# A change to a kernel

A Trainium2 kernel in Tile. Each change is traced through the code before it is run; then its result is given, and at the end why.

## The inputs

From the reference program:

~~~python
kernel_name = 'mk_adaln_attn_ffn_d2_seqx_r4_903e4a'
~~~

The reference program's inputs, by name, type and shape:

~~~text
x: float32 [8, 512, 256]
cond_1024: float32 [8, 256]
L0_cond_weight: float32 [1, 256, 256, 1]
L0_attn_adj_rows: int32 [32768]
L0_attn_adj_cols: int32 [32768]
L0_attn_adj_vals: float32 [32768]
L0_attn_wq: float32 [256, 64]
L0_attn_wk: float32 [256, 64]
L0_attn_wv_w: float32 [256, 256]
L0_attn_wv_b: float32 [256]
L0_attn_qkv_w: float32 [256, 1536]
L0_attn_out_w: float32 [512, 256]
L0_attn_out_b: float32 [256]
L0_attn_conv_w: float32 [8, 1, 33, 1]
L0_cond2_Wx: float32 [256, 1024]
L0_cond2_Wh: float32 [256, 1024]
L0_cond2_b: float32 [1024]
L0_ffn_Wq: float32 [256, 1024]
L0_ffn_bq: float32 [1024]
L0_ffn_Wk: float32 [256, 1024]
L0_ffn_bk: float32 [1024]
L0_ffn_Wv: float32 [256, 1024]
L0_ffn_bv: float32 [1024]
L0_ffn_Wr: float32 [256, 16]
L0_ffn_br: float32 [16]
L0_ffn_Wo: float32 [256, 256]
L0_ffn_bo: float32 [256]
L1_cond_base_up: float32 [256, 256]
L1_cond_base_down: float32 [256, 256]
L1_cond_ln_gamma: float32 [256]
L1_cond_ln_beta: float32 [256]
L1_cond_W1: float32 [256, 256]
L1_cond_bias1: float32 [256]
L1_cond_W2: float32 [256, 8192]
L1_cond_bias2: float32 [8192]
L1_attn_norm_weight: float32 [256]
L1_attn_w_qkv: float32 [3072, 256]
L1_attn_w_out: float32 [256, 1024]
L1_attn_persist_mem: float32 [16, 4, 64]
L1_cond2_Wx: float32 [256, 256]
L1_cond2_Wh: float32 [256, 256]
L1_cond2_b: float32 [256]
L1_ffn_gate_w: float32 [256, 16]
L1_ffn_gate_b: float32 [16]
L1_ffn_shared_wg: float32 [256, 128]
L1_ffn_shared_wu: float32 [256, 128]
L1_ffn_shared_wd: float32 [128, 256]
L1_ffn_experts_wg: float32 [16, 256, 128]
L1_ffn_experts_wu: float32 [16, 256, 128]
L1_ffn_experts_wd: float32 [16, 128, 256]
~~~

## The kernel

This version passes the check below. Parts that the changes do not touch are left out, as marked.

~~~python
from contextlib import ExitStack
from itertools import islice
import numpy as np
import concourse.bass as bass
import concourse.tile as tile
from concourse import mybir
from concourse.masks import make_causal_mask, make_identity
F32 = mybir.dt.float32
I32 = mybir.dt.int32
U32 = mybir.dt.uint32
AF = mybir.ActivationFunctionType
ALU = mybir.AluOpType
# ... lines 13 to 15 left out
P = 128
B = 8
S = 512
D = 256
E = 32768
NEG = -1.0e30
GT = 16
ORDERED = {mybir.EngineType.PE, mybir.EngineType.DVE, mybir.EngineType.Activation}
class State:
    def __init__(self, tc, inp, es):
# ... lines 26 to 28 left out
        self.ident = c.tile([P, P], F32, name="ident")
# ... lines 30 to 40 left out
        self.xT = c.tile([P, 2, B, S], F32, name="xT")
        with tc.tile_pool(name="c_ps", bufs=1, space=PSUM) as ps:
            pt = ps.tile([P, 2, B], F32, name="pt")
# ... lines 44 to 46 left out
            ph = ps.tile([P, 2, B], F32, name="ph")
# ... lines 48 to 50 left out
    def pool(self, es, name, bufs=1, space=None):
# ... lines 52 to 54 left out
def bcast_rows(ap, parts, dims, offset=0):
# ... lines 56 to 72 left out
def nystrom(K, early, denseT, xgT):
    nc, inp = K.nc, K.inp
    ident, ones = K.ident, K.ones
    mm = nc.tensor.matmul
    H, PR, M = 8, 4, 64
    with ExitStack() as es:
        npool = K.pool(es, "n")
        big = K.pool(es, "n_big", 7)
        sp = K.pool(es, "n_s", 2)
# ... lines 82 to 104 left out
        for pr in range(PR):
# ... lines 106 to 114 left out
        for pr in range(PR):
# ... lines 116 to 151 left out
        X = npool.tile([P, PR, M], F32, name="X")
# ... lines 153 to 157 left out
        ZT = zp.tile([P, PR, M], F32, name="ZT", tag="ZT")
        nc.vector.tensor_scalar(Z, XT, rs, None, ALU.mult)
        nc.vector.tensor_scalar(ZT, X, rs, None, ALU.mult)
        for it in range(6):
            py = pairs(XT, Z, "py")
            pyt = pairs(Z, XT, "pyt")
            T = zp.tile([P, PR, M], F32, name="T", tag="T")
# ... lines 165 to 167 left out
            for n in (1, 2):
                px = pairs(YT, T, "px")
                T = zp.tile([P, PR, M], F32, name="T", tag="T")
# ... lines 171 to 174 left out
            ZT = zp.tile([P, PR, M], F32, name="ZT", tag="ZT")
# ... lines 176 to 179 left out
        for pr in range(PR):
# ... lines 181 to 192 left out
        for pr in range(PR):
# ... lines 194 to 236 left out
        pw = pairs(ZT, kv, "pw")
# ... lines 238 to 240 left out
        for pr in range(PR):
# ... lines 242 to 253 left out
        for dc in range(2):
            pg = ps.tile([P, S], F32, name="pg", tag="mm")
# ... lines 256 to 258 left out
def modulated(K, pool, dr, denseT):
    nc, inp = K.nc, K.inp
    ident, xT = K.ident, K.xT
    mm = nc.tensor.matmul
    with ExitStack() as es:
        tp = K.pool(es, "a_wt")
        ep = K.pool(es, "a_e", 8)
        sp = K.pool(es, "a_w", 3)
# ... lines 267 to 277 left out
        for b in range(B):
            for dc in range(2):
                pt = ps.tile([P, 2, 2, P], F32, name="pt", tag="mm")
# ... lines 281 to 301 left out
        for b in range(B):
# ... lines 303 to 307 left out
            for dc in range(2):
                pd = ps.tile([P, 2, D], F32, name="pd", tag="mm")
# ... lines 310 to 321 left out
class Edges:
    G = 8
    NE = E // P
    NG = NE // G
    def __init__(self, K, es, dr):
        nc, inp = K.nc, K.inp
        self.K = K
        NE = self.NE
# ... lines 330 to 334 left out
        with K.tc.tile_pool(name="x_i", bufs=1) as ip, K.tc.tile_pool(name="x_ps", bufs=1, space=PSUM) as ps:
# ... lines 336 to 347 left out
    def indices(self, ip, ps):
        K, nc, inp, NE = self.K, self.K.nc, self.K.inp, self.NE
# ... lines 350 to 360 left out
        pt = ps.tile([P, 2, P], F32, name="pct")
# ... lines 362 to 370 left out
    def sums(self, enc0, es, alpha):
        K, G, NG = self.K, self.G, self.NG
        nc, mm = K.nc, K.nc.tensor.matmul
# ... lines 374 to 376 left out
        rp = K.pool(es, "x_r", 8)
        sp = K.pool(es, "x_s", 2)
# ... lines 379 to 397 left out
        for g in range(NG + 2):
# ... lines 399 to 407 left out
            if g > 1:
                for j in range(HG):
                    for h in range(2):
# ... lines 411 to 413 left out
                        rows.append((j, h, t))
            if g + 1 < NG:
                picks(g + 1)
            if 0 < g <= NG:
                p = pt_.tile([P, HG, P], F32, name="pt", tag="pt")
                t = ks.pop(g - 1)
                for j in range(HG):
                    nc.tensor.transpose(p[:, j, :], t[:, j * P : (j + 1) * P], K.ident)
                kg[g - 1] = sp.tile([P, HG, P], F32, name="kg", tag="kg")
                nc.scalar.copy(kg[g - 1], p)
            for j, h, t in rows:
                mm(U[64 * h : 64 * h + 64, :], kg[g - 2][:, j, 64 * h : 64 * h + 64], t, start=(g == 2 and j == 0), stop=(g == NG + 1 and j == HG - 1))
            kg.pop(g - 2, None)
# ... lines 427 to 434 left out
        pr = pk.tile([P, S], F32, name="pr", tag="pk")
        mm(pr, K.ones, qu, start=True, stop=True)
        nmA = wp.tile([P, 1], F32, name="nmA")
        smA = wp.tile([P, 1], F32, name="smA")
        nc.vector.tensor_reduce(nmA, pr, AX.X, ALU.max, negate=True)
        nc.scalar.activation(alpha, pr, AF.Exp, bias=nmA, accum_out=smA)
        nc.vector.reciprocal(smA, smA)
        nc.vector.tensor_scalar(alpha, alpha, smA, 0.5, ALU.mult, ALU.mult)
def l0_attention(K, es, states):
    nc, tc, inp = K.nc, K.tc, K.inp
    xT = K.xT
    mm = nc.tensor.matmul
# ... lines 447 to 452 left out
    def gating(gp, pp):
        TT, STT = nc.vector.tensor_tensor, nc.vector.scalar_tensor_tensor
        for t in range(0, S, GT):
            ts = slice(t, t + GT)
            d, x = denseT[:, :, :, ts], xT[:, :, :, ts]
# ... lines 458 to 481 left out
    with ExitStack() as e1:
# ... lines 483 to 485 left out
        with tc.tile_pool(name="n_pre", bufs=1) as pool:
# ... lines 487 to 490 left out
        with ExitStack() as e2:
            enc0 = K.pool(e2, "a_wv").tile([P, 2, S], F32, name="enc0")
            nc.vector.tensor_tensor(enc0, denseT[:, :, 0, :], xgT, ALU.add)
            with tc.manual_schedule(engines=ORDERED):
                for g, _ in enumerate(edges.sums(enc0, e2, alpha)):
# ... lines 496 to 499 left out
    for _ in range(5):
# ... lines 501 to 509 left out
def lstm(K, hT, rest, weights, extra, pp):
    nc, inp = K.nc, K.inp
    ident, xT = K.ident, K.xT
    mm = nc.tensor.matmul
    TT = nc.vector.tensor_tensor
    XB = GT
    RB = 8
    with ExitStack() as es:
        wp = K.pool(es, "l_w")
        sp = K.pool(es, "l_s", 3)
        rp = K.pool(es, "l_r", 2)
# ... lines 521 to 524 left out
        pick = ident.rearrange("p (b t) -> p t b", b=B)
# ... lines 526 to 529 left out
        X = sp.tile([P, 4, 2, B], F32, name="X", tag="X")
        nc.vector.memset(X[:, 3], 0.0)
        def project(t0, pools=(psx,)):
            xw = xp.tile([P, 1024], F32, name="xw", tag="xw")
            xc = xp.tile([P, 2, P], F32, name="xc", tag="xc")
            for k in range(2):
                nc.gpsimd.tensor_copy(xc[:, k].rearrange("p (b t) -> p b t", b=B), xT[:, k, :, t0 : t0 + XB])
            yield xw
            for n in range(4):
                c = slice(n * 256, n * 256 + 256)
                px = pools[n % len(pools)].tile([P, S], F32, name="px", tag=("px", "pv")[n % len(pools)])[:, 0:256]
                for k in range(2):
                    mm(px, xc[:, k], wx[:, k, c], start=(k == 0), stop=(k == 1))
                    if k == 1:
                        nc.vector.tensor_tensor(xw[:, c], px, bias[:, c], ALU.add)
# ... lines 545 to 547 left out
        def seed(t, xw):
            for dst, lo, hi in parts(t):
                for j in range(4):
                    mm(dst[32 * j : 32 * j + B], pick[:, t % XB, :], xw[:, j * 256 + lo : j * 256 + hi], start=True, stop=False)
        proj = project(0, (psx, pp))
        xw = next(proj)
        for _ in proj:
# ... lines 555 to 558 left out
        seed(0, xw)
        next(rest)
        E = mybir.EngineType
        es.enter_context(K.tc.manual_schedule(engines={E.PE, E.Activation, E.DVE}))
        for t in range(S):
            if t % RB == 0:
                last = ring
                ring = rp.tile([P, RB, 2, B], F32, name="ring", tag="ring")
# ... lines 567 to 571 left out
            if t + 1 < S:
                if t % XB == XB - 1:
                    xw = nxt
                seed(t + 1, xw)
            G = sp.tile([P, 4, 2, 32], F32, name="G", tag="G")
            nc.vector.transpose(G[:, 0:2].rearrange("p g k b -> p (g k b)"), pgi[t % 2].rearrange("p g n -> p (g n)"))
            nc.scalar.activation(X[:, 0:2], G[:, 0:2, :, 0:B], AF.Sigmoid)
            to = sp.tile([P, 2, B], F32, name="to", tag="to", bufs=2)
            for g, ps, th, f in ((2, pgg[t % 2], X[:, 2], AF.Tanh), (3, pgo[t % 2], to, AF.Sigmoid)):
                nc.vector.transpose(G[:, g].rearrange("p k b -> p (k b)"), ps)
                nc.scalar.activation(th, G[:, g, :, 0:B], f)
            pr = sp.tile([P, 2, 2, B], F32, name="pr", tag="pr")
            TT(pr, X[:, 0:2], X[:, 2:4], ALU.mult)
            X = sp.tile([P, 4, 2, B], F32, name="X", tag="X")
            TT(X[:, 3], pr[:, 0], pr[:, 1], ALU.add)
            th = sp.tile([P, 2, B], F32, name="th", tag="th")
            nc.scalar.activation(th, X[:, 3], AF.Tanh)
            TT(ring[:, t % RB], to, th, ALU.mult)
            at = t % XB
            if at < 7 or at == XB - 1:
# ... lines 592 to 594 left out
            if at == 6 and t - 6 + XB < S:
                proj = project(t - 6 + XB)
# ... lines 597 to 599 left out
            if t % RB == RB - 1:
                nc.vector.tensor_reduce(K.hpart[:, t // RB], ring.rearrange("p t k b -> p k b t"), AX.X, ALU.add)
                nc.scalar.copy(hT[:, :, :, t - RB + 1 : t + 1], ring.rearrange("p t k b -> p k b t"))
        for _ in extra:
            pass
def in_turn(soft, heads, more):
    soft, heads = iter(soft), iter(heads)
    def give():
        while more:
            if next(more[0], more) is not more:
                return
            more.pop(0)
# ... lines 612 to 624 left out
def routed_heads(K, hT, T):
    nc, inp = K.nc, K.inp
    ident, ones, xT = K.ident, K.ones, K.xT
    mm = nc.tensor.matmul
    NH, NA = 16, 4
    with ExitStack() as es:
# ... lines 631 to 635 left out
        sp = K.pool(es, "f_s", 4)
# ... lines 637 to 644 left out
        nc.vector.tensor_reduce(hsum, K.hpart.rearrange("p n k b -> p k b n"), AX.X, ALU.add)
# ... lines 646 to 652 left out
        nc.vector.tensor_reduce(nm, lg, AX.X, ALU.max, negate=True)
# ... lines 654 to 662 left out
        nc.vector.tensor_reduce(sm, gi[:, 0, :], AX.X, ALU.add)
# ... lines 664 to 668 left out
        for b in range(B):
            nc.vector.tensor_scalar(gd[:, b], gi, ident[0:B, b : b + 1], None, ALU.mult)
# ... lines 671 to 700 left out
        W, Q, V, SM, ET, OT = {}, {}, {}, {}, {}, {}
        def gather(b):
            w = gp.tile([P, 2, NA, 192], F32, name="w", tag="w")
            bs = gp.tile([P, 4, 3], F32, name="bs", tag="bs")
            for s in range(NA):
                row = nc.sync.value_load(wof[0:1, b, s : s + 1], min_val=0, max_val=(NH - 1) * D)
                nc.sync.dma_start(out=w[:, :, s, :], in_=inp["moh_w"][bass.ds(row, D), :].rearrange("(k p) n -> p k n", p=P))
# ... lines 708 to 715 left out
        def prepare(b):
# ... lines 717 to 724 left out
            bg = gp.tile([P, 4], F32, name="bg", tag="bg", bufs=3)
# ... lines 726 to 752 left out
        def scores(b, c):
            pe = [psc.tile([P, S], F32, name="pe", tag="pe") for _ in range(NA)]
# ... lines 755 to 761 left out
            sm = SM[b, c] = [mp.tile([P, S], F32, name="sm", tag="sm") for _ in range(NA)]
            for a in range(NA):
                nc.vector.tensor_reduce(nm[:, a : a + 1], pe[a], AX.X, ALU.max, negate=True)
# ... lines 765 to 772 left out
        def transposes(b, c):
            sm = SM.pop((b, c))
            ET[b, c] = []
            for a in range(NA):
                pt = ptr.tile([P, 4, P], F32, name="pt", tag="pt")
                for j in range(4):
                    nc.tensor.transpose(pt[:, j, :], sm[a][:, j * P : (j + 1) * P], ident)
                t = ep.tile([P, 4, P], F32, name="eT", tag="eT")
                (nc.scalar.copy if a % 2 else nc.vector.tensor_copy)(t, pt)
                ET[b, c].append(t)
                yield
        def average(b, c):
            eT, bg = ET.pop((b, c)), W[b][3]
# ... lines 786 to 795 left out
        def output(b):
            for dc in range(2):
# ... lines 798 to 800 left out
                nc.vector.scalar_tensor_tensor(xT[:, dc, b, :], px, K.cols[:, 4 + dc : 5 + dc], xT[:, dc, b, :], ALU.add, ALU.add)
# ... lines 802 to 805 left out
        for pieces in (project(0, 0), project(0, 1), values(0)):
            for _ in pieces:
# ... lines 808 to 810 left out
        def step(n):
# ... lines 812 to 820 left out
            first, second = order
            def give(queue):
                while queue:
                    if next(queue[0], queue) is not queue:
                        return
                    queue.pop(0)
            soft = scores(*units[n]) if n < len(units) else iter(())
            turned = transposes(*units[n - 1]) if n else iter(())
            for _ in range(2):
                next(turned, None)
            give(first)
            for _ in turned:
# ... lines 833 to 846 left out
        with K.tc.manual_schedule(engines=ORDERED):
            for n in range(len(units) + 1):
                step(n)
        for _ in output(B - 1):
            pass
class Layer1:
    def __init__(self, K, es, wd):
# ... lines 854 to 856 left out
        self.down = load_kp(nc, wp, inp["base_down"], "down", D)
# ... lines 858 to 874 left out
        for pr in range(8):
            nc.tensor.matmul(bank, pmv[:, pr, :], self.wout[:, pr, :], start=(pr == 0), stop=(pr == 7))
        nc.vector.tensor_copy(self.pmo, bank)
def adaptive_hidden(K, hT):
    nc, inp = K.nc, K.inp
    mm = nc.tensor.matmul
    with ExitStack() as es:
# ... lines 882 to 893 left out
        nc.vector.tensor_reduce(st[:, 0:1], K.cond, AX.X, ALU.add)
# ... lines 895 to 903 left out
        pt = ps.tile([P, 2, B], F32, name="pt", tag="ps")
        for k in range(2):
            nc.tensor.transpose(pt[:, k, :], xm[:, k * P : (k + 1) * P], K.ident[:B, :B])
        nc.vector.tensor_copy(cT, pt)
        for m in range(2):
            ph = ps.tile([P, B], F32, name="ph", tag="ps")
            for k in range(2):
                mm(ph, w1[:, k, m * P : (m + 1) * P], cT[:, k, :], start=(k == 0), stop=(k == 1))
            nc.scalar.activation(hT[:, m, :], ph, AF.Gelu, bias=K.cols[:, 6 + m : 7 + m])
def adaptive_weights(K, wd, hT, pp):
    nc, inp = K.nc, K.inp
    mm = nc.tensor.matmul
    with ExitStack() as es:
        sp = K.pool(es, "d_s", 2)
        for n in range(16):
# ... lines 919 to 923 left out
            pw = pp.tile([P, S], F32, name="pw", tag="pv")[0:B, :]
            for k in range(2):
                mm(pw, hT[:, k, :], w2[:, k, :], start=(k == 0), stop=(k == 1))
                yield
            ws = sp.tile([B, S], F32, name="ws")
            for h in range(2):
                hs = slice(h * 256, h * 256 + 256)
                nc.vector.tensor_tensor(ws[:, hs], pw[:, hs], b2[:, hs], ALU.add)
# ... lines 932 to 934 left out
class Attention:
    def __init__(self, K, T, es):
        self.K, self.T, nc = K, T, K.nc
# ... lines 938 to 943 left out
        self.rp = K.pool(es, "t_r", 3)
# ... lines 945 to 947 left out
        self.sp = K.pool(es, "t_s", 4)
# ... lines 949 to 953 left out
    def bank(self, shape, name):
        return self.pmm.tile(shape, F32, name=name, tag="mm")
    def adapt(self, b):
        K, T, nc, mm = self.K, self.T, self.K.nc, self.K.nc.tensor.matmul
# ... lines 958 to 962 left out
        for dst, base, lhs, rhs in ((Wd, T.down, 2, 3), (Wu, T.up, 1, 0)):
            pw = self.bank([P, 2, D], "pw")
            for k in range(2):
                mm(pw[:, k, :], ab[:, lhs, k * P : (k + 1) * P], ab[:, rhs, :], start=True, stop=True)
            nc.vector.tensor_tensor(dst, pw, base, ALU.add)
# ... lines 968 to 970 left out
        for m in range(2):
            pm_ = self.bank([P, S], "pm_")
            for k in range(2):
                mm(pm_, Wd[:, k, m * P : (m + 1) * P], K.xT[:, k, b, :], start=(k == 0), stop=(k == 1))
            nc.scalar.activation(mid[:, m, :], pm_, AF.Gelu)
            yield
    def residual(self, b):
        K, nc, mm = self.K, self.K.nc, self.K.nc.tensor.matmul
        y = self.yp.tile([P, 2, S], F32, name="y")
        for m in range(2):
# ... lines 981 to 983 left out
            nc.vector.tensor_tensor(y[:, m, :], py, K.xT[:, m, b, :], ALU.add)
            yield
        self.y = y
    def norm(self, b):
        K, nc, mm, y = self.K, self.K.nc, self.K.nc.tensor.matmul, self.y
# ... lines 989 to 1000 left out
        for c in range(4):
            mm(pb[:, c, :], rstd[:, c : c + 1].to_broadcast([P, P]), K.ident, start=True, stop=True)
# ... lines 1003 to 1006 left out
    def rotated(self, b, g, i):
        K, T, nc, mm = self.K, self.T, self.K.nc, self.K.nc.tensor.matmul
# ... lines 1009 to 1013 left out
        A, R = [], []
        for h in range(2):
# ... lines 1016 to 1018 left out
            a = self.rp.tile([P, S], F32, name="ra", tag="ra")
            r = self.rp.tile([P, S], F32, name="rr", tag="rr")
            nc.vector.tensor_tensor(a, pp, T.cos, ALU.mult)
            nc.vector.tensor_tensor(r, pp, T.sin, ALU.mult)
            A.append(a)
            R.append(r)
# ... lines 1025 to 1028 left out
    def values(self, b, g):
        T, nc, mm = self.T, self.K.nc, self.K.nc.tensor.matmul
        v = self.v[b, g] = self.vp.tile([P, 4, D], F32, name="v", tag="v")
        for cc in range(2):
# ... lines 1033 to 1037 left out
            nc.scalar.copy(v[:, 2 * cc : 2 * cc + 2, :], pv)
            yield
    def scores(self, b, g, c):
        T, nc, mm = self.T, self.K.nc, self.K.nc.tensor.matmul
# ... lines 1042 to 1044 left out
        at = slice(c * P, n)
        lo = 4 if c == 3 else 0
        pe = [self.psc.tile([P, S], F32, name="pe", tag="pe") for _ in range(4)]
# ... lines 1048 to 1055 left out
        sm = [self.mp.tile([P, 4 + S], F32, name="sm", tag="sm") for _ in range(4)]
        nm = self.sp.tile([P, 4], F32, name="nm", tag="nm")
        su = self.sp.tile([P, 4], F32, name="su", tag="su")
        if lo:
            first = self.sp.tile([P, 4], F32, name="first", tag="first")
            for a in range(4):
                nc.vector.tensor_scalar(sm[a][:, 0:4], pp[:, a, :], -1.0 / 8.0, None, ALU.mult)
            nc.vector.tensor_reduce(first, pp, AX.X, ALU.max)
            nc.vector.tensor_scalar(first, first, -1.0 / 8.0, None, ALU.mult)
        rc = self.sp.tile([P, 4], F32, name="rc", tag="rc")
        if g == 0:
            self.pme[b, c] = self.sp.tile([P, 16, 4], F32, name="pme", tag=f"pme{c}", bufs=2)
        self.sm[b, g, c] = sm
        for a in range(4):
            nc.vector.tensor_tensor_reduce(
                out=sm[a][:, lo:w], in0=pe[a][:, 0 : w - lo], in1=T.mask[:, S - n + lo : 4 + S], scale=-1.0 / 8.0,
                scalar=first[:, a : a + 1] if lo else 3.0e38, op0=ALU.add, op1=ALU.min, accum_out=nm[:, a : a + 1],
# ... lines 1073 to 1082 left out
    def transposes(self, b, g, c):
        K, nc = self.K, self.K.nc
        sm = self.sm.pop((b, g, c))
        eT = self.eT[b, g, c] = []
        m = (4, 2, 1, 1)[c]
        for i in range(4 // m):
            w = m * (c + 1)
            pt = self.ptr.tile([P, 4, P], F32, name="pt", tag="pt")
            t = self.ep.tile([P, 4, P], F32, name="eT", tag="eT")
            for a in range(m):
                for j in range(c + 1):
                    at = a * (c + 1) + j
                    nc.tensor.transpose(pt[:, at, :], sm[i * m + a][:, 4 + j * P : 4 + (j + 1) * P], K.ident)
                eT.append(t[:, a * (c + 1) : (a + 1) * (c + 1), :])
            (nc.vector.tensor_copy if i % 2 == 0 and c else nc.scalar.copy)(t[:, 0:w, :], pt[:, 0:w, :])
            yield
    def average(self, b, g, c):
        nc, mm = self.K.nc, self.K.nc.tensor.matmul
        eT, v = self.eT.pop((b, g, c)), self.v[b, g]
# ... lines 1102 to 1104 left out
        for pr in range(2):
# ... lines 1106 to 1109 left out
        nc.scalar.copy(self.oT[b, g][:, :, c * P : (c + 1) * P], po)
    def output(self, b, dc, half):
        K, T, nc, mm = self.K, self.T, self.K.nc, self.K.nc.tensor.matmul
        if dc == half == 0:
            pt = self.bank([64, 4, P], "ptm")
            for c in range(4):
                nc.tensor.transpose(pt[:, c, :], self.pme.pop((b, c)).rearrange("p h m -> p (h m)"), K.ident)
            self.eM = self.yp.tile([64, S], F32, name="eM")
            nc.vector.tensor_copy(self.eM, pt.rearrange("p c q -> p (c q)"))
# ... lines 1119 to 1125 left out
        nc.vector.tensor_tensor(K.xT[:, dc, b, t], px, K.xT[:, dc, b, t], ALU.add)
        yield
def l1_attention(K, T):
    def all_of(pieces):
        for _ in pieces:
            pass
    with ExitStack() as es:
        A = Attention(K, T, es)
# ... lines 1134 to 1140 left out
        def step(n):
            now, past = (units[n] if n < len(units) else None), (units[n - 1] if n else None)
            first, rest = [], []
            if now:
# ... lines 1145 to 1150 left out
                if c == 0:
                    first += more(1)
                    rest += more((3, 1, 1, 1)[g])
                    rest += [out(1)] if b and g == 1 else []
                elif nb < B:
                    rest.append((A.rotated(nb, ng, 1), A.rotated(nb, ng, 0), A.values(nb, ng))[c - 1])
                if c == 3:
                    first += [out((0, 2, 3)[g])] if b and g < 3 else []
                    if not first and rest:
                        first.append(rest.pop())
            pieces = (p for x in (first, rest) for y in x for p in y)
            soft = iter(A.scores(*now)) if now else iter(())
            turned = A.transposes(*past) if past else iter(())
            for _ in range(2):
                next(turned, None)
            if first and (past is None or past[2] > 1):
                next(pieces, None)
            for _ in turned:
                pass
            next(soft, None)
            if n % 2 == 0 and n:
                for u in units[n - 2 : n]:
                    A.average(*u)
            next(soft, None)
            next(pieces, None)
            next(soft, None)
            for _ in pieces:
                pass
        with K.tc.manual_schedule(engines=ORDERED):
            for n in range(len(units) + 1):
                step(n)
        for dc in range(2):
            for half in range(2):
                all_of(A.output(B - 1, dc, half))
# ... lines 1185 to 1191 stand in the diff
        K.nc.gpsimd.tensor_copy(xc[:, k].rearrange("p (b t) -> p b t", b=B), K.xT[:, k, :, n * XB : (n + 1) * XB])
    K.nc.sync.dma_start(out=M.xres[n * P : (n + 1) * P, :], in_=xc.rearrange("p k t -> p (k t)"))
    return xc
def saved_x(K, M, n):
    if n not in M.saved and n < S // XB:
        M.saved[n] = M.hp.tile([P, 2, P], F32, name="xc", tag="xc", bufs=2)
        K.nc.sync.dma_start(out=M.saved[n].rearrange("p k t -> p (k t)"), in_=M.xres[n * P : (n + 1) * P, :])
def rnn_project(K, M):
    ahead = [chunk_x(K, M, n, "xp") for n in (1, 2)]
    for n in range(1, S // XB):
        xc = ahead.pop(0)
        if n + 2 < S // XB:
            ahead.append(chunk_x(K, M, n + 2, "xp"))
        for m in range((n - 1) * 2 * M.NT // (S // XB - 1), n * 2 * M.NT // (S // XB - 1)):
            K.nc.sync.dma_start(out=M.xs[m // M.NT][m % M.NT * P : (m % M.NT + 1) * P, :], in_=M.zero)
        px = (M.psx, M.pxt)[n % 2].tile([P, D], F32, name="px", tag=("px", "xt")[n % 2])
        for k in range(2):
            K.nc.tensor.matmul(px, xc[:, k], M.wx[:, k, :], start=(k == 0), stop=(k == 1))
            if k == 1:
                M.later(lambda n=n, px=px: K.nc.vector.tensor_tensor(M.xw[:, n, :], px, M.rbias, ALU.add))
            yield 1
def expert_weights(K, M):
    src = M.experts.rearrange("(e p) n -> p e n", p=P)
    for e in range(16):
# ... lines 1216 to 1226 stand in the diff
    at = t % XB
    if at == 0:
        M.last, M.ring = M.ring, M.rg.tile([P, XB, 2, 32], F32, name="ring", tag="ring")
    pg = M.pg[t % 2]
    for k in range(2):
# ... lines 1232 to 1239 stand in the diff
class Experts:
    NE = 16
    def __init__(self, K, M, nb):
        self.K, self.M, self.nb = K, M, nb
        self.C, self.first = BLOCKS[nb], sum(BLOCKS[:nb])
        self.NT = (2 * P * self.C + self.NE * (P - 1)) // P
        self.xs, self.ys = M.xs[nb % 2], M.ys[nb % 2][0 : self.NT * P]
        self.hr, self.acc = [], []
# ... lines 1248 to 1254 stand in the diff
    def chunk(self, c, ring):
        K, M, NE = self.K, self.M, self.NE
        nc, mm, later = K.nc, K.nc.tensor.matmul, M.later
        t0 = (self.first + c) * XB
        hT = M.hp.tile([P, 2, B, XB], F32, name="hT", tag="hT")
        for k in range(2):
            nc.gpsimd.tensor_copy(hT[:, k], ring[:, :, k, 0:B].rearrange("p t b -> p b t"))
        for n in range(2):
            saved_x(K, M, t0 // XB + n)
        xc = M.saved[t0 // XB]
# ... lines 1265 to 1301 stand in the diff
        yield 0
        pd = M.pd.tile([P, D], F32, name="pd", tag="pd")
        mm(pd, a, M.wd, start=True, stop=False)
        yield 1
        pj = pd.rearrange("p (j k r) -> p k j r", j=4, k=2)
        for k in range(2):
            mm(pj[:, k], xc[:, k], K.ident, start=False, stop=(k == 1))
        acc = M.ap.tile([P, D], F32, name="acc", tag="acc", bufs=27)
        self.acc.append(acc)
        later(
            lambda: nc.vector.tensor_tensor(
                acc.rearrange("p (j k r) -> p j k r", j=4, k=2),
                pd.rearrange("p (j k r) -> p j k r", j=4, k=2),
                hr.rearrange("p (k j r) -> p j k r", j=4, k=2),
                ALU.add,
            )
        )
        yield 1
    def rank(self):
        K, M, NE, NT, C, rp, top = self.K, self.M, self.NE, self.NT, self.C, self.rp, self.top
        nc, mm = K.nc, K.nc.tensor.matmul
        ti = rp("ti", [C, 2])
        nc.vector.tensor_copy(ti, self.topi[:, :, 0:2])
        oh = [rp(f"oh{i}", [C, NE]) for i in range(2)]
        for i in range(2):
            nc.vector.tensor_tensor(
                oh[i], M.iota.unsqueeze(1).to_broadcast([P, C, NE]), ti[:, :, i : i + 1].to_broadcast([P, C, NE]), ALU.is_equal
            )
        yield 0
        both = rp("both", [C, NE])
        nc.vector.tensor_tensor(both, oh[0], oh[1], ALU.add)
        run, half = rp("run", [C + 1, NE]), rp("half", [C + 1, NE])
# ... lines 1334 to 1345 left out
        pk = M.psx.tile([P, C + 1, NE], F32, name="pk", tag="px")
# ... lines 1347 to 1350 left out
        ni, nt, end, base = rp("ni", [NE], I32), rp("nt", [NE]), rp("end", [NE]), rp("base", [NE])
# ... lines 1352 to 1355 left out
        nc.vector.tensor_tensor_scan(end, K.ones[:, 0:NE], nt, 0.0, ALU.mult, ALU.add)
# ... lines 1357 to 1359 left out
        rk = rp("rk", [C, NE])
        nc.vector.tensor_tensor(rk, pk[:, 0:C, :], base.unsqueeze(1).to_broadcast([P, C, NE]), ALU.add)
        self.row, rf = rp("row", [C, 2], I32), rp("rf", [C, 2])
        for i in range(2):
            nc.vector.tensor_tensor(oh[i], oh[i], rk, ALU.mult)
            nc.vector.tensor_reduce(rf[:, :, i], oh[i], AX.X, ALU.add)
            if i == 0:
                yield 0
        nc.vector.tensor_copy(self.row, rf)
        yield 0
        le = M.rp.tile([P, 2 * max(BLOCKS) + 15, NE], F32, name="le", tag="le", bufs=1)[:, 0:NT]
        nc.vector.tensor_tensor(le, end.unsqueeze(1).to_broadcast([P, NT, NE]), M.tile[:, 0:NT].unsqueeze(2).to_broadcast([P, NT, NE]), ALU.is_le)
        yield 0
        ex = rp("ex", [NT])
        nc.vector.tensor_reduce(ex, le, AX.X, ALU.add)
        yield 0
        self.wrow = rp("wrow", [NT], I32)
        nc.vector.tensor_scalar(self.wrow, ex, float(NE - 1), None, ALU.min)
        rs = rp("rs", [C])
        self.tw = rp("tw", [C, 2])
        nc.vector.tensor_tensor(rs, top[:, :, 0], top[:, :, 1], ALU.add)
        yield 0
        nc.vector.reciprocal(rs, rs)
        nc.vector.tensor_tensor(self.tw, top[:, :, 0:2], rs.unsqueeze(2).to_broadcast([P, C, 2]), ALU.mult)
        yield 0
        group = f"scatter{self.nb}"
        for c in range(C):
            for i in range(2):
                w = nc.gpsimd.indirect_dma_start(
                    out=self.xs[:, :],
                    out_offset=bass.IndirectOffsetOnAxis(ap=self.row[:, c, i : i + 1], axis=0),
                    in_=self.hr[c],
                    in_offset=None,
                )
                self.paced(w)
# ... lines 1395 to 1401 stand in the diff
        W, X, A, T = {}, {}, {}, {}
        def whose(m):
            n = min(4, NT - m)
            _, v = nc.values_load_multi_w_load_instructions(
                self.wrow[0:1, m : m + n], engines=[mybir.EngineType.Pool], min_val=0, max_val=self.NE - 1,
                skip_runtime_bounds_check_because="the expert is a count, limited to NE - 1 by a minimum", bass_reorder=False,
            )
            for i in range(n):
                W[m + i] = v[i]
        def fetch(m):
            if m % 4 == 0:
                whose(m)
            e, W[m] = bass.ds(W[m], 1), M.wp.tile([P, 768], F32, name="w", tag="w")
            nc.gpsimd.tensor_copy(W[m][:, 0 : 2 * D], M.wgu[:, e, :].rearrange("p o n -> p (o n)"))
# ... lines 1416 to 1430 stand in the diff
                mm(pg, W[m][:, k * D + g * P : k * D + (g + 1) * P], X[m][:, k, :], start=(k == 0), stop=(k == 1))
            if g == 0:
                A[m] = M.sp.tile([P, P], F32, name="ea", tag="ea")
            else:
                X.pop(m)
            a = A[m]
            def part():
                if g == 0:
                    nc.scalar.activation(a, pg, AF.Sigmoid)
                nc.vector.tensor_tensor(a, pg, a, ALU.mult)
            later(part)
        def down(m):
            py = M.pd.tile([P, D], F32, name="py", tag="pd")
            M.last = mm(py, A.pop(m), W.pop(m)[:, 2 * D : 3 * D], start=True, stop=True)
            def keep():
                y = M.sp.tile([P, D], F32, name="y", tag="y")
# ... lines 1447 to 1470 stand in the diff
        for c in range(C + 2):
            for i in range(2):
                if c < C:
                    y = Y[c, i] = M.sp.tile([P, D], F32, name="yg", tag="yg", bufs=6)
                    self.paced(
                        nc.gpsimd.indirect_dma_start(
                            out=y, out_offset=None, in_=self.ys[:, :], in_offset=bass.IndirectOffsetOnAxis(ap=self.row[:, c, i : i + 1], axis=0)
                        )
                    )
                    for _ in range(2 if M.left else 0):
                        yield 0
                if c > 1:
                    acc = self.acc[c - 2]
                    nc.vector.scalar_tensor_tensor(acc, Y.pop((c - 2, i)), self.tw[:, c - 2, i : i + 1], acc, ALU.mult, ALU.add)
                yield 0
            yield 0
            if c > 1:
                t0 = (self.first + c - 2) * XB
                nc.sync.dma_start(out=M.out[:, t0 : t0 + XB, :], in_=acc)
def rnn_moe(K, out):
    nc, inp = K.nc, K.inp
    with ExitStack() as es:
        wp = K.pool(es, "m_w")
        M = Scope()
        M.NT = 2 * max(BLOCKS) + 15
        dr = K.pool(es, "m_dram", 1, DRAM)
        M.xs = [dr.tile([M.NT * P, D], F32, name=f"xs{i}") for i in range(2)]
        M.ys = [dr.tile([M.NT * P, D], F32, name=f"ys{i}") for i in range(2)]
        M.wgu = K.xT.rearrange("p k b t -> p (k b t)").rearrange("p (e n) -> p e n", e=16)
        M.xres = dr.tile([S // XB * P, D], F32, name="xres")
        M.saved = {}
        M.wdn = wp.tile([P, 16, D], F32, name="wdn")
        M.zero = wp.tile([P, D], F32, name="zero")
        nc.vector.memset(M.zero, 0.0)
        M.experts = inp["experts"]
        M.wx = load_kp(nc, wp, inp["rnn_wx"], "wx", 256)
        M.wh = load_kp(nc, wp, inp["rnn_wh"], "wh", 256)
        M.rbias = wp.tile([P, D], F32, name="rbias")
        nc.sync.dma_start(out=M.rbias, in_=inp["rnn_b"].partition_broadcast(P))
        M.wr = load_kp(nc, wp, inp["gate_w"], "wr", 16)
        M.rb = wp.tile([P, 16], F32, name="rb")
        nc.sync.dma_start(out=M.rb, in_=inp["gate_b"].partition_broadcast(P))
        M.wg = load_kp(nc, wp, inp["shared_wg"], "wg", P)
        M.wu = load_kp(nc, wp, inp["shared_wu"], "wu", P)
        M.wd = wp.tile([P, D], F32, name="wd")
        nc.sync.dma_start(out=M.wd, in_=inp["shared_wd"])
        M.iota = wp.tile([P, 16], F32, name="iota")
        M.tile = wp.tile([P, M.NT], F32, name="tile")
        M.pcol = wp.tile([P, 1], F32, name="pcol")
        col = wp.tile([P, P], F32, name="col")
        for t, n, m in ((M.iota, 16, 0), (M.tile, M.NT, 0), (M.pcol, 1, 1), (col, P, 0)):
            nc.gpsimd.iota(t, [[1, n]], base=0, channel_multiplier=m, allow_small_or_imprecise_dtypes=True)
        M.before = wp.tile([P, P], F32, name="before")
        nc.vector.tensor_scalar(M.before, col, M.pcol, None, ALU.is_gt)
        M.out = out
        M.xw = wp.tile([P, S // XB, D], F32, name="xw")
        M.rp = K.pool(es, "m_r", 2)
        M.sp = K.pool(es, "m_s", 4)
        M.wp = K.pool(es, "m_e", 4)
        M.ap = K.pool(es, "m_a", 2)
        M.rg = K.pool(es, "m_rg", 3)
        M.hp = K.pool(es, "m_h", 2)
        M.psx = K.pool(es, "m_px", 1, PSUM)
        psg = K.pool(es, "m_pg", 1, PSUM)
        M.pg = [psg.tile([P, 64], F32, name=f"pg{i}") for i in range(2)]
        for t in M.pg:
            nc.vector.memset(t, 0.0)
        M.pxt = K.pool(es, "m_xt", 1, PSUM)
        M.pgu = K.pool(es, "m_gu", 2, PSUM)
        M.pd = K.pool(es, "m_pd", 2, PSUM)
        M.ring = None
# ... lines 1542 to 1545 left out
        nc.vector.tensor_tensor(M.xw[:, 0, :], px, M.rbias, ALU.add)
        due = []
        M.later = due.append
        rnn_seed(K, M, 0)
        E = mybir.EngineType
# ... lines 1551 to 1555 left out
        def advance(queue):
            while queue:
                used = next(queue[0], None)
                if used is not None:
                    return used
                queue.pop(0)
            return 0
        big, ranks, chunks, gathers = [rnn_project(K, M), expert_weights(K, M)], [], [], []
        def ranked(x):
            yield from x.rank()
            for _ in range(4):
                yield 0
            big.append(tiled(x))
        def tiled(x):
            yield from x.tiles()
            gathers.append(x.collect())
        def chunk(x, c, ring):
            yield from x.chunk(c, ring)
            if c == x.C - 1:
                ranks.append(ranked(x))
        M.left = True
        nb, at = -1, 0
        with K.tc.manual_schedule(engines={E.PE, E.Activation, E.DVE}):
            for t in range(S):
                if t % XB == 0:
                    if t == XB * sum(BLOCKS[: nb + 1]):
                        nb += 1
                        block, at = Experts(K, M, nb), 0
                rnn_step(K, M, t)
# ... lines 1585 to 1591 stand in the diff
            while chunks or ranks or big or gathers:
                consume()
                M.left = bool(chunks or ranks or big)
                advance(ranks)
                advance(gathers)
                if advance(chunks) or advance(big):
                    M.pace = M.last
            consume()
NAMES = [
    "x", "cond", "cond_p", "cols", "weightT", "qkv_w", "out_w", "wq", "wk", "wv_w", "conv", "rows", "cols_i", "vals",
    "lstm_wx", "lstm_wh", "lstm_b", "moh_w", "moh_b", "moh_wr", "moh_br", "moh_wo",
    "ada_w1", "ada_w2", "ada_b2", "ln_gamma", "ln_beta", "base_down", "base_upT",
    "w_qkvT", "w_outT", "cos", "sin", "pm_k", "pm_kd", "pm_v",
    "rnn_wx", "rnn_wh", "rnn_b", "gate_w", "gate_b", "shared_wg", "shared_wu", "shared_wd", "experts",
]
def two_layers_kernel(tc, *args):
    inp, out = dict(zip(NAMES, args)), args[-1]
    with ExitStack() as es:
        K = State(tc, inp, es)
        with tc.tile_pool(name="wd", bufs=1, space=DRAM) as dp, ExitStack() as eh:
            wd = dp.tile([B, 8192], F32, name="wd")
            gT = eh.enter_context(tc.tile_pool(name="gT", bufs=1, side="right")).tile([P, 2, B], F32, name="gT")
            el = eh.enter_context(ExitStack())
            def states():
                hp = eh.enter_context(tc.tile_pool(name="hT", bufs=1, side="right"))
                lw = el.enter_context(tc.tile_pool(name="l_w", bufs=1, side="right"))
# ... lines 1618 to 1624 left out
            with ExitStack() as e1:
                T = Layer1(K, e1, wd)
# ... lines 1627 to 1636 left out
def lay_out(i):
# ... lines 1638 to 1644 left out
    def gates(w):
        w = w.reshape(w.shape[:-1] + (4, 4, 64))
        return w[..., [0, 1, 3, 2], :, :].swapaxes(-2, -3).reshape(w.shape[:-3] + (1024,))
    def rank_major(w):
        w = w.reshape(w.shape[:-1] + (4, D, 8)).swapaxes(-1, -2)
        return np.stack([w[..., n, :, F].transpose(1, 2, 0) if n % 2 == 0 and w.ndim > 3 else w[..., n, :, :][..., F] if n % 2 == 0 else w[..., n, :, :] for n in range(4)], -3).reshape(w.shape[:-3] + (-1,))
# ... lines 1651 to 1659 left out
    for pr in range(8):
# ... lines 1661 to 1724 left out
def kernel(**inputs):
# ... lines 1726 to 1730 left out
    for name in NAMES:
        a = np.ascontiguousarray(laid[name])
        arrays[f"in_{name}_dram"] = a
        args.append(nc.dram_tensor(f"in_{name}_dram", a.shape, mybir.dt.from_np(a.dtype), kind="ExternalInput").ap())
    args.append(nc.dram_tensor("out_0_dram", (B, S, D), F32, kind="ExternalOutput").ap())
# ... lines 1736 to 1739 left out
~~~

## The check

Each version is built for the chip and then run in the instruction-level simulator with its race detector on. The run must end, and the outputs must be finite and agree with the reference within bounds. A version can fail by a data race, a semaphore race, a deadlock, NaN or inf, wrong values, a read of memory that it has not written, or a refusal by the build. The simulator fills memory that was never written with NaN and refuses most reads of bytes that still belong to an earlier tile. Tile gives a tile its slot at its first write; tiles of one tag take their slots in the order in which the code first writes them, while other ready work may be reordered; a deadlock over slots is found when the kernel is built. The race detector takes semaphore waits and drains, with what follows from them, as order. Queue order serves between TensorE's matmuls and transposes, except in the row-tile case below; on another engine it does not order a compute instruction's write after an earlier compute instruction's read, whatever the distance. It also counts as data races, when nothing orders them, two engines on one PSUM bank and 32-partition quadrant, reads included; two matmuls from different row tiles of one tiling mode into one bank and quadrant; and two Pool instructions in which different Q7 cores both read or both write the same 16 partitions, the cores being counted from each operand's start partition. A wait on an engine's compute instruction covers its earlier compute instructions. Most reads of SBUF or PSUM bytes last written under another tensor's name are refused, padding included.

## Change 1, to the kernel above

~~~diff
--- before.py
+++ after.py
@@ -1185,7 +1185,7 @@
 class Scope:
     pass
 XB = 16
-BLOCKS = (6, 8, 11, 7)
+BLOCKS = (9, 9, 9, 5)
 def chunk_x(K, M, n, tag):
     xc = M.hp.tile([P, 2, P], F32, name=tag, tag=tag, bufs=4)
     for k in range(2):
@@ -1216,11 +1216,11 @@
         K.nc.sync.dma_start(out=M.wgu[:, e], in_=src[:, e, 0 : 2 * D])
         K.nc.sync.dma_start(out=M.wdn[:, e], in_=src[:, e, 2 * D : 3 * D])
         yield 0
-def rnn_seed(K, M, t):
+def rnn_seed(K, M, t, closed=False):
     pick = K.ident.rearrange("p (b t) -> p t b", b=B)
     for j in range(4):
         K.nc.tensor.matmul(
-            M.pg[t % 2][32 * j : 32 * j + B], pick[:, t % XB, :], M.xw[:, t // XB, 64 * j : 64 * j + 64], start=True, stop=False
+            M.pg[t % 2][32 * j : 32 * j + B], pick[:, t % XB, :], M.xw[:, t // XB, 64 * j : 64 * j + 64], start=True, stop=closed
         )
 def rnn_step(K, M, t):
     nc, mm = K.nc, K.nc.tensor.matmul
@@ -1232,8 +1232,6 @@
         hp = K.h0T[:, k, :] if t == 0 else (M.ring[:, at - 1, k, 0:B] if at else M.last[:, XB - 1, k, 0:B])
         for j in range(4):
             mm(pg[32 * j : 32 * j + B], hp, M.wh[:, k, 64 * j : 64 * j + 64], start=False, stop=(k == 1))
-    if t + 1 < S:
-        rnn_seed(K, M, t + 1)
     h = M.hp.tile([P, 64], F32, name="h", tag="h")
     nc.scalar.activation(h, pg, AF.Tanh)
     M.pace = nc.vector.transpose(M.ring[:, at].rearrange("p k b -> p (k b)"), h)
@@ -1248,7 +1246,7 @@
         self.top, self.topi = self.rp("top", [self.C, 8]), self.rp("topi", [self.C, 8], U32)
     def rp(self, name, shape, dt=F32):
         most = {self.C: max(BLOCKS), self.C + 1: max(BLOCKS) + 1, self.NT: 2 * max(BLOCKS) + 15}.get(shape[0], shape[0])
-        return self.M.rp.tile([P, most] + shape[1:], dt, name=name, tag=name)[:, 0 : shape[0]]
+        return self.M.rp.tile([P, most] + shape[1:], dt, name=name, tag=name, bufs=3 if name in ("row", "tw", "wrow") else 2)[:, 0 : shape[0]]
     def paced(self, dma):
         info = mybir.DependencyInfo(mybir.DependencyClass.Sync, mybir.DependencyReason.SCHED_ONLY)
         self.K.tc.add_manual_dep(dma.ins, self.M.pace.ins.name, info, reason="one at a time")
@@ -1265,37 +1263,36 @@
         hk = [hT[:, k].rearrange("p b t -> p (b t)") for k in range(2)]
         yield 0
         yield 0
-        pr = M.pd.tile([P, NE], F32, name="pr", tag="pd")
+        ph = M.pd.tile([P, D + NE], F32, name="ph", tag="pd")
+        pr, pt = ph[:, D : D + NE], ph[:, 0:D]
         for k in range(2):
             mm(pr, hk[k], M.wr[:, k, :], start=(k == 0), stop=(k == 1))
+        for k in range(2):
+            nc.tensor.transpose(pt[:, k * P : (k + 1) * P], hk[k], K.ident)
         rl = M.sp.tile([P, NE], F32, name="rl", tag="rl")
-        def logits():
-            nc.vector.tensor_tensor(rl, pr, M.rb, ALU.add)
-            nc.scalar.activation(rl, rl, AF.Sigmoid)
-        later(logits)
-        yield 1
-        pt = M.pd.tile([P, 2, P], F32, name="pt", tag="pd")
-        for k in range(2):
-            nc.tensor.transpose(pt[:, k, :], hk[k], K.ident)
         hr = M.ap.tile([P, D], F32, name="hr", tag="hr", bufs=16)
         self.hr.append(hr)
         def turned():
-            nc.scalar.copy(hr, pt.rearrange("p k t -> p (k t)"))
+            nc.vector.tensor_tensor(rl, pr, M.rb, ALU.add)
+            nc.scalar.activation(rl, rl, AF.Sigmoid)
+            nc.scalar.copy(hr, pt)
+        later(turned)
+        yield 1
+        pw = M.pgu.tile([P, 2, P], F32, name="pw", tag="gu")
+        for k in range(2):
+            mm(pw[:, 0], M.wg[:, k, :], hk[k], start=(k == 0), stop=(k == 1))
+        def first():
             nc.vector.max(out=self.top[:, c, :], in_=rl)
             nc.vector.max_index(out=self.topi[:, c, :], in_max=self.top[:, c, :], in_values=rl)
-        later(turned)
-        pw = [M.pgu.tile([P, P], F32, name="pw", tag="gu")]
-        mm(pw[0], M.wg[:, 0, :], hk[0], start=True, stop=False)
+        later(first)
         yield 1
-        mm(pw[0], M.wg[:, 1, :], hk[1], start=False, stop=True)
-        pw.append(M.pgu.tile([P, P], F32, name="pw", tag="gu"))
         for k in range(2):
-            mm(pw[1], M.wu[:, k, :], hk[k], start=(k == 0), stop=(k == 1))
+            mm(pw[:, 1], M.wu[:, k, :], hk[k], start=(k == 0), stop=(k == 1))
         a = M.sp.tile([P, P], F32, name="a", tag="a")
         def act():
-            nc.scalar.activation(a, pw[0], AF.Sigmoid)
-            nc.vector.tensor_tensor(a, pw[0], a, ALU.mult)
-            nc.vector.tensor_tensor(a, pw[1], a, ALU.mult)
+            nc.scalar.activation(a, pw[:, 0], AF.Sigmoid)
+            nc.vector.tensor_tensor(a, pw[:, 0], a, ALU.mult)
+            nc.vector.tensor_tensor(a, pw[:, 1], a, ALU.mult)
         later(act)
         yield 1
         yield 0
@@ -1395,7 +1392,6 @@
                 K.tc.declare_no_dep(w.ins, group=group, reason="rows of their own")
                 K.tc.add_to_no_dep_group(group, w.ins)
                 yield 0
-                yield 0
     def tiles(self):
         K, M, NT = self.K, self.M, self.NT
         nc, mm, later = K.nc, K.nc.tensor.matmul, M.later
@@ -1416,15 +1412,12 @@
             nc.gpsimd.tensor_copy(W[m][:, 2 * D : 3 * D], M.wdn[:, e, :].rearrange("p o n -> p (o n)"))
             X[m] = M.sp.tile([P, D], F32, name="x", tag="x", bufs=6)
             nc.sync.dma_start(out=X[m], in_=self.xs[m * P : (m + 1) * P, :])
-        def turn(m, k):
-            if k == 0:
-                T[m] = M.pxt.tile([P, 2, P], F32, name="pt", tag="xt"), M.sp.tile([P, 2, P], F32, name="xT", tag="xT")
-            pt, xT = T[m]
-            nc.tensor.transpose(pt[:, k, :], X[m][:, k * P : (k + 1) * P], K.ident)
-            later(lambda: nc.scalar.copy(xT[:, k, :], pt[:, k, :]))
-            if k == 1:
-                T.pop(m)
-                X[m] = xT
+        def turn(m):
+            pt = M.pxt.tile([P, 2, P], F32, name="pt", tag="xt")
+            for k in range(2):
+                nc.tensor.transpose(pt[:, k, :], X[m][:, k * P : (k + 1) * P], K.ident)
+            xT = X[m] = M.sp.tile([P, 2, P], F32, name="xT", tag="xT")
+            later(lambda: nc.scalar.copy(xT, pt))
         def gate(m, g):
             pg = M.pgu.tile([P, P], F32, name="pg", tag="gu")
             for k in range(2):
@@ -1447,24 +1440,23 @@
                 nc.scalar.copy(y, py)
                 nc.sync.dma_start(out=self.ys[m * P : (m + 1) * P, :], in_=y)
             later(keep)
-        for m in range(3):
+        for m in range(4):
             fetch(m)
-        for k in range(2):
-            turn(0, k)
-        yield 1
+        for m in range(2):
+            turn(m)
+            yield 1
         for m in range(NT + 1):
-            for n in range(3):
-                if n < 2 and m < NT:
+            if m < NT:
+                for n in range(2):
                     gate(m, n)
-                    if m + 1 < NT:
-                        turn(m + 1, n)
                     yield 1
-                if n == 2:
-                    if m:
-                        down(m - 1)
-                    if m + 3 < NT:
-                        fetch(m + 3)
-                    yield 1
+            if m:
+                down(m - 1)
+            if m + 2 < NT:
+                turn(m + 2)
+            if m + 4 < NT:
+                fetch(m + 4)
+            yield 1
     def collect(self):
         K, M, nc = self.K, self.M, self.K.nc
         C, Y = self.C, {}
@@ -1585,7 +1577,10 @@
                 consume()
                 advance(ranks)
                 advance(gathers)
-                advance(chunks) or advance(big)
+                idle = not (advance(chunks) or advance(big))
+                if t + 1 < S:
+                    for i in range(2 * idle, -1, -1):
+                        rnn_seed(K, M, t + 1, i > 0)
                 if t % XB == XB - 1:
                     chunks.append(chunk(block, at, M.ring))
                     at += 1
~~~

### Trace

1. Hunks in order.
   - `BLOCKS` becomes (9, 9, 9, 5).
   - `rnn_seed` gains `closed`, which sets `stop`. The seed leaves `rnn_step`.
   - `rp` gives `row`, `tw`, `wrow` three slots.
   - `chunk`: logits and transposes share one `pd` bank `ph`. The two shared projections share one `gu` bank `pw`. The deferred work is regrouped.
   - `rank`: one yield fewer per scatter.
   - `tiles`: `turn(m)` does both halves in one step, and runs two tiles ahead. `fetch` runs four ahead.
   - Main loop: the seed follows the advance, and is issued three times when idle.

2. Shapes from `BLOCKS`. The sum is 32 = S / XB. For C=9, `NT` = (2304 + 2032) // 128 = 33, and `M.NT` = 2*9 + 15 = 33. For C=5, (1280 + 2032) // 128 = 25. The keys of `most` are 9, 10, 33 or 5, 6, 25, and none equals NE=16. The zeroing loop in `rnn_project` ends at 31 * 66 // 31 = 66 tiles, which is all of both `xs` tensors. `M.tile` has 33 columns. SBUF shrinks where 11 became 9, and the third slots add 72 + 72 + 132 bytes of data, before padding. Shapes agree.

3. Do `acc` (27 slots) and `hr` (16 slots) still suffice? A chunk now has five `yield 1`, so about 11 of 16 steps go to `big`. Tiles of a 9-block take 2 + 66 + 34 = 102 big steps, about 148 time steps. Block 0's last chunk runs from t=144. Its rank takes some 35 to 45 yields (a few are left out), so its tiles run from about t=190 to 340, and its collect, about 69 yields, ends near t=410. The 28th `acc` is block 3's chunk 0, written after t=448. The 17th `hr` is block 1's chunk 7, near t=272, long after block 0's scatter. Both reuses come after the releasing work in code order.

4. The same timeline serves the other blocks. Block 1's tiles run about 340 to 490. Block 2 scatters into `xs[0]` near 460, when block 0's tile reads are over. `row`, `tw`, `wrow` of block 3 are the fourth tiles and need block 0's collect, which is past; `wrow` needs only block 0's tiles. Block 2's `top` needs block 0's rank, which is past. Block 3's tiles write `ys[1]` only after block 2's tiles, and Tile orders those writes behind block 1's gathers.

5. `M.last` is both the ring and the last `down` matmul. After t=496 it is a ring until a `down` runs; the tail sets `M.pace = M.last` and takes `.ins`. Is there a `down` in 497..511? `big` is busy then, with block 1's end or block 2's beginning. Block 2's first `down` is its eighth big step, about 12 time steps after 485, and one follows every three. The tail therefore gets an instruction.

6. `ph`: 272 fp32 is 1088 bytes, one bank. The `pr` group runs start to stop, then two transposes write columns 0 to 255. A start clears bits over the bank, not data, as the Trainium skill's PSUM page states, and `pr` is already complete. Readers: `nc.vector.tensor_tensor(rl, pr, M.rb, ALU.add)` on VectorE, then ScalarE's `activation(rl, rl, ...)`, then `nc.scalar.copy(hr, pt)`. Can the copy collide with VectorE's read? The activation reads `rl` and so waits for VectorE, and the copy follows it in ScalarE's fixed order. The PSUM page calls that queue strict FIFO. The copy cannot start ahead of that wait. Closed.

7. `pw`: [P, 2, P] is 1024 bytes, one bank. Column group 0 closes before group 1 starts, one step later. Does a reader touch the bank between? `first` reads only `rl` and `self.top`; `act` is queued after group 1. ScalarE reads `pw[:, 0]`, and VectorE's multiply needs the result `a`, so those reads are ordered. The chunk's `yield 1` keeps `big` off, so no `gu` tile comes between the two halves. `rl` is complete when `first` runs, since `turned` was consumed a step earlier. PSUM stays at 1+2+1+2+2 = 8 banks.

8. `turn`. First trips: `turn(0)`, yield, `turn(1)`, yield, then `gate(0, 0)`. The copy of 0 is consumed at the next step, before `turn(1)` takes the single `xt` bank. Middle: in step m, `turn(m + 2)` reads `X[m + 2]`, fetched two trips earlier, and `gate(m + 2)` comes three steps later, after the copy. Last: m=30 turns 32, and m=33 only does `down(32)`. The closure holds its own `pt` and `xT`. `xT` needs about three of four slots, and `x` four of six.

9. `fetch` and the `w` tag with four slots. `fetch(0..3)` fill all four. At m=0 `fetch(4)` comes before `down(0)` in the code. Is this a cycle? `W[4]` needs the release of `W[0]`, whose last reader is `down(0)`. TensorE gets there through `gate(1, ...)`, with `W[1]` already filled. For a later fetch, such as `fetch(7)` with `down(3)`, chunk matmuls between need `hT` from a Pool copy written after that fetch. With Pool held in code order that would close a loop, but `manual_schedule(engines={E.PE, E.Activation, E.DVE})` leaves Pool out, so the ready `hT` copy passes the blocked one. Slots of the tag are still taken in order, and `X[4]`'s load is on sync. No other Pool work feeding `down(0)` depends on `W[4]`. At m%4 == 0 `whose` fills `W[m..m+3]` before any of them is a tile, and at m=32 it loads one.

10. Seed. At step t it writes `M.pg[(t + 1) % 2]`, last read by the Tanh of t-1, which Tile makes TensorE wait for. When idle, `range(2, -1, -1)` gives i = 2, 1, 0: two closed repeats, and an open one. Each has `start=True`, so each overwrites with the same values and none adds up. The four outputs lie in four quadrants and all use the full 128-row contraction, hence one row tile. `xw[:, 1]` is needed at t=15 and was emitted at t=1; chunk 31 is projected near t=40. At t=511 no seed is issued.

11. Scatter spacing: each scatter still depends on that step's `M.pace`, and rows within a block are distinct, so one yield fewer changes timing only.

12. Weighing. No certain fault appears. The riskiest new access is the fifth `w` tile in four slots, closed by Pool being outside `manual_schedule`. Next is the shared `ph` bank, closed by the `rl` dependence. The forecast is that the version passes, with residual doubt on the slot wait.

Verdict before the run: it passes the check (chance of passing: 82 in 100).

### Result

The version passed the check. It also gave the right result on a Trainium2 chip.

## Why change 1 passed

A near version deadlocked:

~~~text
DeadlockException: Deadlock detected!
Tile row_58342 (needed by I-58368, InstTensorCopy from kernel.py::1367) is waiting for a slot of tag 'row' (without tag= or offset=, a tile's tag is its name) of pool 'm_r' (bufs=2); all of that tag's slots are held by row_53086, row_56627.
Tile pg_58408 (needed by I-58409, InstMatmult from kernel.py::1426) is waiting for a slot of tag 'gu' of pool 'm_gu' (bufs=2); all of that tag's slots are held by pg_58369, pg_58378.
[cut]
~~~

From that version to this one:

~~~diff
--- before.py
+++ after.py
@@ -1217,9 +1217,9 @@
         K.nc.sync.dma_start(out=M.wdn[:, e], in_=src[:, e, 2 * D : 3 * D])
         yield 0
-def rnn_seed(K, M, t):
+def rnn_seed(K, M, t, closed=False):
     pick = K.ident.rearrange("p (b t) -> p t b", b=B)
     for j in range(4):
         K.nc.tensor.matmul(
-            M.pg[t % 2][32 * j : 32 * j + B], pick[:, t % XB, :], M.xw[:, t // XB, 64 * j : 64 * j + 64], start=True, stop=False
+            M.pg[t % 2][32 * j : 32 * j + B], pick[:, t % XB, :], M.xw[:, t // XB, 64 * j : 64 * j + 64], start=True, stop=closed
         )
 def rnn_step(K, M, t):
@@ -1233,6 +1233,4 @@
         for j in range(4):
             mm(pg[32 * j : 32 * j + B], hp, M.wh[:, k, 64 * j : 64 * j + 64], start=False, stop=(k == 1))
-    if t + 1 < S:
-        rnn_seed(K, M, t + 1)
     h = M.hp.tile([P, 64], F32, name="h", tag="h")
     nc.scalar.activation(h, pg, AF.Tanh)
@@ -1249,5 +1247,5 @@
     def rp(self, name, shape, dt=F32):
         most = {self.C: max(BLOCKS), self.C + 1: max(BLOCKS) + 1, self.NT: 2 * max(BLOCKS) + 15}.get(shape[0], shape[0])
-        return self.M.rp.tile([P, most] + shape[1:], dt, name=name, tag=name)[:, 0 : shape[0]]
+        return self.M.rp.tile([P, most] + shape[1:], dt, name=name, tag=name, bufs=3 if name in ("row", "tw", "wrow") else 2)[:, 0 : shape[0]]
     def paced(self, dma):
         info = mybir.DependencyInfo(mybir.DependencyClass.Sync, mybir.DependencyReason.SCHED_ONLY)
@@ -1580,7 +1578,8 @@
                 advance(ranks)
                 advance(gathers)
-                if not (advance(chunks) or advance(big)) and t + 1 < S:
-                    for _ in range(2):
-                        rnn_seed(K, M, t + 1)
+                idle = not (advance(chunks) or advance(big))
+                if t + 1 < S:
+                    for i in range(2 * idle, -1, -1):
+                        rnn_seed(K, M, t + 1, i > 0)
                 if t % XB == XB - 1:
                     chunks.append(chunk(block, at, M.ring))
~~~

The easiest place to break is the `row` tag. The third and fourth blocks' ranks come 80 steps apart (last chunks appended at t=431 and t=511), against 144 for the earlier pairs. By the yields, block 1's tiles end near t=490 and its `collect` takes 69 more, so it is still gathering when block 3's `nc.vector.tensor_copy(self.row, rf)` is issued in the tail.

With `bufs=2` that copy needs block 1's slot. The message shows it: `row_58342` waits while `row_53086` and `row_56627` hold both. The ids are 3541 apart, then 1715, which makes the holders likely blocks 1 and 2 and the waiter block 3.

VectorE keeps code order inside `manual_schedule`. Block 1's remaining gathers are paced on later `down` matmuls, and their `yg` slots are freed by later VectorE work, all behind the stuck copy. The wait of `pg_58408` for tag `gu` fits: both holders need `part` on VectorE.

Here `bufs=3 if name in ("row", "tw", "wrow") else 2` lets block 3's tile, the fourth of its tag, wait only for block 0's slot, whose gathers end near t=410. The deciding rule, that a tile waits for a slot of its tag while the engine holds code order, comes from the code and the message.

The trace in hindsight. Step 4 decided it: "`row`, `tw`, `wrow` of block 3 are the fourth tiles and need block 0's collect, which is past". It does not say that two slots would fail, and step 12 ranks the `w` tag as riskiest instead.

Step 8 is false: "`gate(m + 2)` comes three steps later". It comes four later: after `turn(m + 2)` come two gates of m+1 and one `down` step, then `gate(m + 2, 0)`. Its conclusion stands.

The result settles step 9's doubt that `fetch(4)` might block Pool. Steps 3 to 5 rest partly on rank lines that are left out; step 11's distinct rows do too.

To carry over. When block sizes change and a rank can run while an older block is still gathering, count for each tag read by the late stage how many blocks are alive at the closest pair of ranks, including the tail loop, and compare with its `bufs`.
